# A change to a kernel

A Trainium2 kernel in Tile for eight cores. Each change is traced through the code before it is run; then its result is given, and at the end why.

## The inputs

From the reference program:

~~~python
kernel_name = 'mk_adj_resnorm_d2_adj_512_8be6e3'
def setup_float32(seed: int = 0):
    np.random.seed(seed)
    _w = jnp.asarray
    def _rec_inputs():
        import jax
        import jax.numpy as jnp
        _gk = jax.random.key(0)
        x = -0.001547 + 1.001 * jax.random.normal(jax.random.fold_in(_gk, 1), (128, 128, 512), jnp.float32)
        _w = (1.0 + jnp.arange(128, dtype=jnp.float32)) ** -0.5
        _w = _w / _w.mean()
        _pij = jnp.clip(0.125 * _w[:, None] * _w[None, :], 0.0, 1.0)
        _a = jax.random.uniform(jax.random.fold_in(_gk, 2), (128, 128)) < _pij
        _a = jnp.logical_or(_a, jnp.swapaxes(_a, -1, -2))
        _a = jnp.logical_or(_a, jnp.eye(128, dtype=bool))
        _af = _a.astype(jnp.float32)
        _af = _af * jax.random.uniform(jax.random.fold_in(_gk, 3), (128, 128), jnp.float32, 0.05, 0.237401)
        adj = _af
        return x, adj
    x, adj = _rec_inputs()
    def _L0_gnn_setup():
        import jax, jax.numpy as jnp
        import numpy as np
        key = jax.random.key(0)
        k1, k2, k3, k4 = jax.random.split(key, 4)
        B, D, N = (4, 128, 512)
        scale = 1.0 / np.sqrt(2 * D)
        x = jax.random.normal(k1, (B, D, N), dtype=jnp.float32)
        W1 = jax.random.normal(k2, (D, D), dtype=jnp.float32) * scale
        W2 = jax.random.normal(k3, (D, D), dtype=jnp.float32) * scale
        b = jax.random.normal(k4, (D,), dtype=jnp.float32) * scale
        return {'x': x, 'W1': W1, 'W2': W2, 'b': b}
    _L0_gnn_all = _L0_gnn_setup()
    _L0_gnn_in = {k: v for k, v in _L0_gnn_all.items() if k in ('b', )}
    del _L0_gnn_all
    def _L1_gnn_setup():
        import jax, jax.numpy as jnp
        import numpy as np
        B, N, D, H = (16, 1025, 512, 8)
        LN_EPS = 1e-05
        def _make_mask(key, n):
            n_proto = n - 1
            adj = jax.random.bernoulli(key, 0.03, (n_proto, n_proto)).astype(jnp.float32)
            adj = jnp.clip(adj + adj.T + jnp.eye(n_proto, dtype=jnp.float32), 0.0, 1.0)
            mask = jnp.zeros((n, n), dtype=jnp.float32)
            mask = mask.at[0, :].set(1.0).at[:, 0].set(1.0)
            mask = mask.at[1:, 1:].set(adj)
            return mask
        key = jax.random.key(0)
        ks = jax.random.split(key, 7)
        s = 1.0 / np.sqrt(D)
        return {'x': jax.random.normal(ks[0], (B, N, D), dtype=jnp.float32), 'w_qkv': jax.random.uniform(ks[1], (D, 3 * D), dtype=jnp.float32, minval=-s, maxval=s), 'w_proj': jax.random.uniform(ks[2], (D, D), dtype=jnp.float32, minval=-s, maxval=s), 'b_proj': jnp.zeros((D,), dtype=jnp.float32), 'ln_gamma': jnp.ones((D,), dtype=jnp.float32), 'ln_beta': jnp.zeros((D,), dtype=jnp.float32), 'attn_mask': _make_mask(ks[3], N)}
    _L1_gnn_all = _L1_gnn_setup()
    _L1_gnn_in = {k: v for k, v in _L1_gnn_all.items() if k in ('w_qkv', 'w_proj', 'b_proj', 'ln_gamma', 'ln_beta', )}
    del _L1_gnn_all
    return {
        "x": x,
        "adj": adj,
        "L0_gnn_b": _L0_gnn_in["b"],
        "L1_gnn_w_qkv": _L1_gnn_in["w_qkv"],
        "L1_gnn_w_proj": _L1_gnn_in["w_proj"],
        "L1_gnn_b_proj": _L1_gnn_in["b_proj"],
        "L1_gnn_ln_gamma": _L1_gnn_in["ln_gamma"],
        "L1_gnn_ln_beta": _L1_gnn_in["ln_beta"],
    }
def setup_inputs():
    return {k: jnp.asarray(v).astype(jnp.bfloat16) for k, v in setup_float32(0).items()}
~~~

## The kernel

This version passes the check below.

~~~python
import concourse.bass as bass
import concourse.tile as tile
from concourse import mybir
from concourse.libnrt import PhysicalAddress, fabric_of
from concourse.masks import make_identity
N_CORES = 8
NODE = 128
BPC = 16
NP = BPC // 2
CHUNKS = [2] * 4 + [1] * 8
T = 128
D = 512
H = 8
HD = 64
EPS = 1e-5
NEG = -1e30
GRAM_MAX = (74 / 64) ** 4
WV_MAX = 512.0
BF = mybir.dt.bfloat16
F32 = mybir.dt.float32
ACTF = mybir.ActivationFunctionType
ALU = mybir.AluOpType
AX = mybir.AxisListType
ENG = mybir.EngineType
def input_shard_spec():
    return {"x": (("core_a", "core_b", "hbm"), None, None)}
def kernel(tc, ins, outs):
    nc = tc.nc
    x = ins["x"]
    adj = ins["adj"]
    w_qkv = ins["L1_gnn_w_qkv"]
    w_proj = ins["L1_gnn_w_proj"]
    b_proj = ins["L1_gnn_b_proj"]
    gamma = ins["L1_gnn_ln_gamma"]
    beta = ins["L1_gnn_ln_beta"]
    out = outs[0]
    out_v = out.rearrange("(r b) n d -> n r b d", r=N_CORES)
    x_v = x.rearrange("b n d -> n b d")
    fabric = fabric_of("TRN2")
    phys_of = {PhysicalAddress.from_phys(k).to_logical(): k for k in range(NODE)}
    from contextlib import ExitStack
    with ExitStack() as es:
        pool = lambda name, bufs, **kw: es.enter_context(tc.tile_pool(name=name, bufs=bufs, **kw))
        const = pool("const", 1)
        keep = pool("keep", 1)
        work = pool("work", 2)
        small = pool("small", 4)
        PS = bass.MemoryType.PSUM
        ps_t = pool("ps_t", 1, space=PS)
        ps_mm = pool("ps_mm", 3, space=PS)
        ps_s = pool("ps_s", 2, space=PS)
        ps_o = pool("ps_o", 1, space=PS)
        land = const.tile([128, N_CORES - 1, BPC, D], BF, name="land")
        nc.scalar.preload_act_table_set("natural_log_exp_and_others")
        wqkv = const.tile([128, 4, 3 * D], BF, name="wqkv")
        wv_ = w_qkv.rearrange("(k p) f -> p k f", p=128)
        adj_t = const.tile([128, 128], BF, name="adj_t")
        wp = const.tile([128, 4, D], BF, name="wp")
        bp_bc = const.tile([128, D], BF, name="bp_bc")
        g_bc = const.tile([128, D], BF, name="g_bc")
        be_bc = const.tile([128, D], BF, name="be_bc")
        xs = [keep.tile([128, 2, D], BF, name=f"x{p}") for p in range(NP)]
        def load_x(p):
            nc.sync.dma_start(out=xs[p][:], in_=x_v[:, 2 * p:2 * p + 2, :])
        def load_w(c):
            fs = slice(c * D, (c + 1) * D)
            nc.sync.dma_start(out=wqkv[:, :, fs], in_=wv_[:, :, fs])
        load_x(0)
        nc.scalar.dma_start(out=adj_t[:], in_=adj[:, :])
        load_w(0)
        load_w(1)
        load_w(2)
        load_x(1)
        nc.sync.dma_start(out=be_bc[:], in_=beta[None, :].to_broadcast([128, D]))
        load_x(2)
        nc.sync.dma_start(out=wp[:], in_=w_proj.rearrange("(k p) f -> p k f", p=128))
        load_x(3)
        for t, src in ((bp_bc, b_proj), (g_bc, gamma)):
            nc.sync.dma_start(out=t[:], in_=src[None, :].to_broadcast([128, D]))
        for p in range(4, NP):
            load_x(p)
        ident = const.tile([128, 128], BF, name="ident")
        make_identity(nc, ident[:])
        mneg = const.tile([128, 4, 128], BF, name="mneg")
        m01 = const.tile([128, 4, 128], BF, name="m01")
        def mask_transpose():
            tpa = ps_mm.tile([128, 4, 128], BF, name="mm")
            nc.tensor.transpose(tpa[:, 0, :], adj_t[:], ident[:])
            return tpa
        def make_m01(tpa):
            for j in range(4):
                nc.vector.tensor_scalar(out=m01[:, j, :], in0=tpa[:, 0, :], scalar1=0.0, scalar2=None,
                                        op0=ALU.not_equal)
        def make_mneg():
            for j in range(4):
                nc.vector.tensor_scalar(out=mneg[:, j, :], in0=adj_t[:], scalar1=0.0, scalar2=NEG,
                                        op0=ALU.is_equal, op1=ALU.mult)
        def warm_up(n):
            ps = ps_s.tile([128, 4, 128], F32, name="s")
            for i in range(n):
                nc.tensor.matmul(ps[:, i % 4, :], lhsT=ident[:], rhs=ident[:], start=True, stop=True)
        eps_t = const.tile([128, 1], F32, name="eps_t")
        nc.vector.memset(eps_t[:], EPS)
        ones = const.tile([1, 128], BF, name="ones")
        nc.vector.memset(ones[:], 1.0)
        def mean_var(src, mv):
            st = small.tile([128, 6], F32, name="st")
            nc.vector.bn_stats(out=st[:], in_=src)
            nc.vector.bn_aggr(out=mv, in_=st[:])
        def rstd(var, k, tag, scale=1.0):
            rs = small.tile([128, k], F32, name=f"rs_{tag}")
            nc.scalar.activation(out=rs[:], in_=var, func=ACTF.Ln, bias=eps_t[:], scale=scale)
            nc.scalar.activation(out=rs[:], in_=rs[:], func=ACTF.Exp, scale=-0.5)
            return rs
        def stats(src, tag):
            mv = small.tile([128, 2], F32, name=f"mv_{tag}")
            mean_var(src, mv[:])
            return mv, rstd(mv[:, 1:2], 1, tag)
        x1s, xTs, qks, vs = {}, {}, {}, {}
        st1 = {}
        def ln1_stats(p):
            mv = small.tile([128, 2, 2], F32, name="mv_1")
            for u in range(2):
                mean_var(xs[p][:, u, :], mv[:, u, :])
            st1[p] = mv
        def ln1_rstd(p):
            st1[p] = st1[p], rstd(st1[p][:, :, 1], 2, "1")
        def ln1_norm(p):
            mv, rs = st1[p]
            for u in range(2):
                x1 = work.tile([128, D], BF, name="x1", bufs=8)
                nc.vector.tensor_scalar(out=x1[:], in0=xs[p][:, u, :], scalar1=mv[:, u, 0:1],
                                        scalar2=rs[:, u:u + 1], op0=ALU.subtract, op1=ALU.mult)
                x1s[2 * p + u] = x1
        def add_beta(b):
            nc.gpsimd.tensor_tensor(out=xs[b // 2][:, b % 2, :], in0=x1s[b][:], in1=be_bc[:], op=ALU.add)
        psum = {}
        def x_transpose(b, early=False):
            tp = (ps_mm if early else ps_t).tile([128, 4, 128], BF, name="mm" if early else "tp")
            for k in range(4):
                nc.tensor.transpose(tp[:, k, :], x1s[b][:, k * 128:(k + 1) * 128], ident[:])
            psum["xT", b] = tp
        def x_copy(b):
            xT = work.tile([128, 4, T], BF, name="xT", bufs=5)
            nc.vector.tensor_copy(xT[:], psum.pop(("xT", b))[:])
            xTs[b] = xT
        def qk_mm(b, c):
            ps = ps_mm.tile([128, 4, T], F32, name="mm")
            for j in range(4):
                m = 4 * c + j
                for k in range(4):
                    nc.tensor.matmul(ps[:, j, :], lhsT=wqkv[:, k, m * 128:(m + 1) * 128],
                                     rhs=xTs[b][:, k, :], start=(k == 0), stop=(k == 3))
            psum["qk", b, c] = ps
        def qk_copy(b, c, copy=nc.scalar.copy):
            if c == 0:
                qks[b] = work.tile([128, 8, T], BF, name="qk", bufs=5)
            copy(out=qks[b][:, 4 * c:4 * c + 4, :], in_=psum.pop(("qk", b, c))[:])
        def v_mm(b):
            ps = ps_mm.tile([128, D], F32, name="mm")
            for k in range(4):
                nc.tensor.matmul(ps[:], lhsT=xTs[b][:, k, :],
                                 rhs=wqkv[:, k, 2 * D:3 * D], start=(k == 0), stop=(k == 3))
            psum["v", b] = ps
        def v_copy(b):
            v = work.tile([128, H, HD + 1], BF, name="v", bufs=4)
            nc.gpsimd.memset(v[:, :, HD:HD + 1], 1.0)
            nc.scalar.copy(out=v[:, :, 0:HD], in_=psum.pop(("v", b))[:].rearrange("p (h d) -> p h d", h=H))
            vs[b] = v
        ets, obs, oTs = {}, {}, {}
        def scores(b, pe_mask=False):
            qk = qks[b]
            ss = [ps_s.tile([128, 4, 128], F32, name="s") for _ in range(2)]
            if pe_mask:
                for par in range(2):
                    nc.tensor.matmul(ss[par][:], lhsT=ident[:], rhs=mneg[:], start=True, stop=False)
            for j in range(4):
                for par in range(2):
                    lo = par * HD
                    nc.tensor.matmul(ss[par][:, j, :], lhsT=qk[lo:lo + HD, 4 + j, :],
                                     rhs=qk[lo:lo + HD, j, :], start=not pe_mask,
                                     stop=not pe_mask or j == 3)
            psum["s", b] = ss
            ets[b] = [None, None]
        def exp(b, par):
            if ("s", b) in psum:
                e = work.tile([128, 4, 128], BF, name="e", bufs=4)
                nc.scalar.activation(out=e[:], in_=psum["s", b][par][:], func=ACTF.Exp, scale=HD ** -0.5)
                ets[b][par] = e
        def mask(b, par):
            if ("s", b) in psum:
                e = ets[b][par]
                nc.gpsimd.tensor_tensor(out=e[:], in0=e[:], in1=m01[:], op=ALU.mult)
        def scores_safe(b, pe_mask=False):
            qk = qks[b]
            ets[b] = []
            for par in range(2):
                lo = par * HD
                sc = ps_s.tile([128, 4, 128], F32, name="s")
                nc.tensor.matmul(sc[:], lhsT=ident[:], rhs=mneg[:], start=True, stop=False)
                for j in range(4):
                    nc.tensor.matmul(sc[:, j, :], lhsT=qk[lo:lo + HD, j, :],
                                     rhs=qk[lo:lo + HD, 4 + j, :], start=False, stop=(j == 3))
                nmx = small.tile([128, 4], F32, name="nmx")
                nc.vector.tensor_reduce(out=nmx[:], in_=sc[:], axis=AX.X, op=ALU.max)
                nc.vector.tensor_scalar(out=nmx[:], in0=nmx[:], scalar1=-(HD ** -0.5), scalar2=None,
                                        op0=ALU.mult)
                e = work.tile([128, 4, 128], BF, name="e", bufs=4)
                for j in range(4):
                    nc.scalar.activation(out=e[:, j, :], in_=sc[:, j, :], func=ACTF.Exp,
                                         bias=nmx[:, j:j + 1], scale=HD ** -0.5)
                tp = ps_t.tile([128, 4, 128], BF, name="tp")
                for j in range(4):
                    nc.tensor.transpose(tp[:, j, :], e[:, j, :], ident[:])
                nc.vector.tensor_copy(e[:], tp[:])
                ets[b].append(e)
        def attn_v(b):
            o = ps_o.tile([128, 2, 512], F32, name="o")
            ov = o[:, :, 0:4 * (HD + 1)].rearrange("p a (j d) -> p a j d", d=HD + 1)
            for par in range(2):
                for j in range(4):
                    nc.tensor.matmul(ov[:, par, j, :], lhsT=ets[b][par][:, j, :], rhs=vs[b][:, 2 * j + par, :],
                                     start=True, stop=True)
            psum["o", b] = ov
        def o_norm(b):
            ov = psum.pop(("o", b))
            ob = work.tile([128, 4, 2, HD], BF, name="ob")
            rc = small.tile([128, 2, 4], F32, name="rc")
            nc.vector.reciprocal(out=rc[:], in_=ov[:, :, :, HD])
            nc.vector.tensor_tensor(out=ob[:].rearrange("p j a d -> p a j d"), in0=ov[:, :, :, 0:HD],
                                    in1=rc[:].unsqueeze(3).to_broadcast([128, 2, 4, HD]), op=ALU.mult)
            obs[b] = ob
        def o_transpose(b):
            tp = ps_t.tile([128, 4, 128], BF, name="tp")
            for k in range(4):
                nc.tensor.transpose(tp[:, k, :], obs[b][:, k, :, :].rearrange("p a d -> p (a d)"), ident[:])
            psum["oT", b] = tp
        def o_copy(b):
            oT = work.tile([128, 4, 128], BF, name="oT")
            nc.scalar.copy(out=oT[:], in_=psum.pop(("oT", b))[:])
            oTs[b] = oT
        def center_proj():
            mu = small.tile([128, 5], F32, name="mu")
            nc.vector.tensor_reduce(out=mu[:, 0:4], in_=wp[:], axis=AX.X, op=ALU.add)
            nc.vector.tensor_reduce(out=mu[:, 4:5], in_=bp_bc[:], axis=AX.X, op=ALU.add)
            nc.vector.tensor_scalar(out=mu[:], in0=mu[:], scalar1=1.0 / D, scalar2=None, op0=ALU.mult)
            for k in range(4):
                nc.vector.tensor_scalar(out=wp[:, k, :], in0=wp[:, k, :], scalar1=mu[:, k:k + 1], scalar2=None,
                                        op0=ALU.subtract)
            nc.vector.tensor_scalar(out=bp_bc[:], in0=bp_bc[:], scalar1=mu[:, 4:5], scalar2=None,
                                    op0=ALU.subtract)
        st = {}
        def proj_mm(b, fused=False):
            ps = ps_mm.tile([128, D], F32, name="mm")
            if fused:
                nc.tensor.matmul(ps[:], lhsT=ones[:], rhs=bp_bc[0:1, :], start=True, stop=False)
            for k in range(4):
                nc.tensor.matmul(ps[:], lhsT=oTs[b][:, k, :], rhs=wp[:, k, :], start=(k == 0 and not fused),
                                 stop=(k == 3))
            psum["p", b] = ps
        def o1_add(b):
            o1 = work.tile([128, D], BF, name="o1")
            nc.vector.tensor_tensor(out=o1[:], in0=psum.pop(("p", b))[:], in1=bp_bc[:], op=ALU.add)
            st["o1", b] = o1
        def o1_of(b):
            return st["o1", b] if ("o1", b) in st else psum["p", b]
        def o1_square(b):
            n = work.tile([128, D], BF, name="n")
            sq = small.tile([128, 1], F32, name="sq")
            nc.scalar.activation(out=n[:], in_=o1_of(b)[:], func=ACTF.Square, accum_out=sq[:])
            st["n", b], st["sq", b] = n, sq
        def s1_add(b):
            eng = nc.gpsimd if ("o1", b) in st else nc.vector
            s1 = work.tile([128, D], BF, name="s1")
            eng.tensor_tensor(out=s1[:], in0=o1_of(b)[:], in1=xs[b // 2][:, b % 2, :], op=ALU.add)
            st["s1", b] = s1
        def rstd2(b):
            st["r2", b] = rstd(st["sq", b][:], 1, "2", scale=1.0 / D)
        def n_scale(b):
            n, rs = st["n", b], st["r2", b]
            if ("o1", b) in st:
                nc.vector.tensor_scalar(out=n[:], in0=o1_of(b)[:], scalar1=rs[:], scalar2=None, op0=ALU.mult)
            else:
                nc.scalar.activation(out=n[:], in_=o1_of(b)[:], func=ACTF.Copy, scale=rs[:])
        def n_gamma(b):
            n = st["n", b]
            nc.vector.tensor_tensor(out=n[:], in0=n[:], in1=g_bc[:], op=ALU.mult)
        def y_stats(b):
            n = st["n", b]
            nc.vector.tensor_tensor(out=n[:], in0=n[:], in1=st["s1", b][:], op=ALU.add)
            mv = small.tile([128, 2], F32, name="mv_3")
            mean_var(n[:], mv[:])
            st["mv", b] = mv
        def rstd3(b):
            st["r3", b] = rstd(st["mv", b][:, 1:2], 1, "3")
        def out_norm(b):
            nc.vector.tensor_scalar(out=xs[b // 2][:, b % 2, :], in0=st["n", b][:], scalar1=st["mv", b][:, 0:1],
                                    scalar2=st["r3", b][:], op0=ALU.subtract, op1=ALU.mult)
        def gather(c, b0, nb, ot):
            cs = slice(b0, b0 + nb)
            for arm in tc.SwitchCoreId([ENG.Pool, ENG.SP], n=NODE):
                r = arm.logical % N_CORES
                base = arm.logical - r
                dst = PhysicalAddress.from_phys(phys_of[base])
                m = lambda pa: fabric.reachable_engines(pa.rid, pa.se_id, dst.rid, dst.se_id)
                if r:
                    cc.remote_dma(land[:, r - 1, cs, :], ot, remote_sem=cc.sems[c],
                                  pid=dst.pnc, routing_id=dst.rid, dma_engine_mask=m(arm.pa))
                else:
                    if c == 0:
                        cc.wait_entry_barrier(synchronizes=[land[:]])
                    total = sum(m(PhysicalAddress.from_phys(phys_of[base + q])).bit_count()
                                for q in range(1, N_CORES))
                    cc.wait_inc(cc.sems[c], total, acquire=[land[:, :, cs, :]])
                    for b in range(b0, b0 + nb):
                        nc.sync.dma_start(out=out_v[:, 1:, b, :], in_=land[:, :, b, :])
                    nc.sync.dma_start(out=out_v[:, 0, cs, :], in_=ot)
        gram = [const.tile([128, 4, 128], BF, name=f"gram{c}") for c in range(2)]
        halves = const.tile([128, 3], F32, name="halves")
        wv_sq = const.tile([128, 4], F32, name="wv_sq")
        def gram_of(c):
            ps = ps_s.tile([128, 4, 128], F32, name="s")
            for j in range(4):
                for k in range(4):
                    w = wqkv[:, k, c * D + j * 128:c * D + (j + 1) * 128]
                    nc.tensor.matmul(ps[:, j, :], lhsT=w, rhs=w, start=(k == 0), stop=(k == 3))
            for lo in (0, HD):
                nc.vector.tensor_copy(gram[c][lo:lo + HD, :, lo:lo + HD], ps[lo:lo + HD, :, lo:lo + HD])
        def guard_init():
            for c in range(2):
                nc.gpsimd.memset(gram[c][:], 0.0)
            nc.gpsimd.memset(halves[:], 0.0)
            nc.gpsimd.memset(halves[0:HD, 0:1], 1.0)
            nc.gpsimd.memset(halves[HD:128, 1:2], 1.0)
            nc.gpsimd.memset(halves[:, 2:3], GRAM_MAX / WV_MAX)
        def wv_squares():
            for k in range(4):
                junk = work.tile([128, D], BF, name="n")
                nc.scalar.activation(out=junk[:], in_=wqkv[:, k, 2 * D:3 * D], func=ACTF.Square,
                                     accum_out=wv_sq[:, k:k + 1])
        def guard_flag():
            ps = ps_s.tile([128, 4, 128], F32, name="s")
            for j in range(4):
                nc.tensor.matmul(ps[:, j, :], lhsT=gram[0][:, j, :], rhs=gram[1][:, j, :], start=True, stop=True)
            sq = work.tile([128, 4, 128], BF, name="e", bufs=4)
            nc.scalar.activation(out=sq[:], in_=ps[:], func=ACTF.Square)
            return sq
        def guard_end(sq):
            part = small.tile([128, 4], F32, name="part")
            nc.vector.tensor_reduce(out=part[:], in_=sq[:], axis=AX.X, op=ALU.add)
            return part
        def guard_last(part):
            ps = ps_s.tile([128, 512], F32, name="s")
            for c in range(2):
                nc.tensor.matmul(ps[0:1, 4 * c:4 * c + 4], lhsT=halves[:, c:c + 1], rhs=part[:], start=True, stop=True)
            for k in range(4):
                nc.tensor.matmul(ps[0:1, 8:9], lhsT=halves[:, 2:3], rhs=wv_sq[:, k:k + 1], start=(k == 0), stop=(k == 3))
            worst = small.tile([1, 1], F32, name="worst")
            nc.vector.tensor_reduce(out=worst[:], in_=ps[0:1, 0:9], axis=AX.X, op=ALU.max)
            flag = const.tile([1, 1], mybir.dt.int32, name="flag")
            nc.vector.tensor_scalar(out=flag[:], in0=worst[:], scalar1=GRAM_MAX, scalar2=None,
                                    op0=ALU.is_le)
            return flag
        chunk_of = [(c, i, n) for c, n in enumerate(CHUNKS) for i in range(n)]
        def send(b):
            c, i, n = chunk_of[b]
            if i == n - 1:
                b0 = b - n + 1
                gather(c, b0, n, xs[b // 2][:, b0 % 2:b0 % 2 + n, :])
        def pipeline(scores_of):
            for t in range(BPC - 2):
                lag = t - 2
                scores_of(t)
                if t >= 1:
                    o_norm(t - 1)
                if lag >= 1:
                    send(lag - 1)
                exp(t, 0)
                if lag >= 0:
                    o1_add(lag)
                mask(t, 0)
                qk_mm(t + 2, 0)
                if lag >= 0:
                    o1_square(lag)
                if t + 4 < BPC:
                    if t % 2 == 0:
                        ln1_stats(t // 2 + 2)
                if t % 2 == 1 and t + 3 < BPC:
                    ln1_norm(t // 2 + 2)
                exp(t, 1)
                if t >= 1:
                    o_transpose(t - 1)
                if lag >= 0:
                    s1_add(lag)
                mask(t, 1)
                if lag >= 0:
                    rstd2(lag)
                qk_copy(t + 2, 0)
                if t >= 1:
                    o_copy(t - 1)
                qk_mm(t + 2, 1)
                if lag >= 0:
                    n_scale(lag)
                    n_gamma(lag)
                if t + 3 < BPC:
                    x_transpose(t + 3)
                    x_copy(t + 3)
                if lag >= 0:
                    y_stats(lag)
                qk_copy(t + 2, 1)
                v_mm(t + 1)
                if t % 2 == 0 and t + 4 < BPC:
                    ln1_rstd(t // 2 + 2)
                if t >= 1:
                    proj_mm(t - 1)
                if lag >= 0:
                    rstd3(lag)
                v_copy(t + 1)
                if lag >= 0:
                    out_norm(lag)
                add_beta(t + 2)
                attn_v(t)
                if t == 0:
                    center_proj()
            b = BPC - 2
            scores_of(b, True)
            o_norm(b - 1)
            send(b - 3)
            exp(b, 0)
            o1_add(b - 2)
            o1_square(b - 2)
            exp(b, 1)
            o_transpose(b - 1)
            s1_add(b - 2)
            rstd2(b - 2)
            o_copy(b - 1)
            scores_of(b + 1, True)
            n_scale(b - 2)
            n_gamma(b - 2)
            v_mm(b + 1)
            exp(b + 1, 0)
            y_stats(b - 2)
            exp(b + 1, 1)
            attn_v(b)
            o_norm(b)
            proj_mm(b - 1)
            v_copy(b + 1)
            rstd3(b - 2)
            o_transpose(b)
            out_norm(b - 2)
            send(b - 2)
            o_copy(b)
            o1_add(b - 1)
            attn_v(b + 1)
            o1_square(b - 1)
            s1_add(b - 1)
            o_norm(b + 1)
            proj_mm(b, True)
            rstd2(b - 1)
            o_transpose(b + 1)
            o_copy(b + 1)
            n_scale(b - 1)
            n_gamma(b - 1)
            o1_square(b)
            s1_add(b)
            proj_mm(b + 1, True)
            y_stats(b - 1)
            rstd2(b)
            n_scale(b)
            rstd3(b - 1)
            n_gamma(b)
            out_norm(b - 1)
            send(b - 1)
            y_stats(b)
            o1_square(b + 1)
            s1_add(b + 1)
            rstd2(b + 1)
            n_scale(b + 1)
            rstd3(b)
            n_gamma(b + 1)
            out_norm(b)
            send(b)
            y_stats(b + 1)
            rstd3(b + 1)
            out_norm(b + 1)
            send(b + 1)
        def arm(scores_of):
            nonlocal cc
            with tc.collective(replica_groups=[list(range(N_CORES))], shared_outs=[land[:]],
                               sems=len(CHUNKS)) as cc:
                with tc.manual_schedule(engines={ENG.PE, ENG.DVE, ENG.Activation, ENG.Pool}):
                    pipeline(scores_of)
        cc = None
        guard_init()
        with tc.manual_schedule(engines={ENG.PE, ENG.DVE, ENG.Activation}):
            warm_up(28)
            ln1_stats(0)
            ln1_rstd(0)
            ln1_norm(0)
            tpa = mask_transpose()
            x_transpose(0, True)
            x_copy(0)
            gram_of(0)
            make_m01(tpa)
            x_transpose(1, True)
            x_copy(1)
            qk_mm(0, 0)
            qk_copy(0, 0)
            wv_squares()
            gram_of(1)
            qk_mm(0, 1)
            qk_copy(0, 1)
            sq = guard_flag()
            qk_mm(1, 0)
            qk_copy(1, 0)
            v_mm(0)
            v_copy(0)
            ln1_stats(1)
            ln1_rstd(1)
            part = guard_end(sq)
            ln1_norm(1)
            qk_mm(1, 1)
            qk_copy(1, 1)
            flag = guard_last(part)
            x_transpose(2, True)
            x_copy(2)
            add_beta(0)
            add_beta(1)
        state = (x1s, xTs, qks, vs)
        saved = [dict(d) for d in state]
        fast = nc.values_load(flag[0:1, 0:1], min_val=0, max_val=1)
        with tc.If(fast) as cmp:
            nc.vector.tensor_scalar(out=mneg[:], in0=m01[:], scalar1=-NEG, scalar2=NEG, op0=ALU.mult, op1=ALU.add)
            arm(scores)
        for d, o in zip(state, saved):
            d.clear()
            d.update(o)
        for d in (psum, st, ets, obs, oTs):
            d.clear()
        with cmp.Else():
            make_mneg()
            arm(scores_safe)
~~~

## The check

Each version is built for the chip and then run in the instruction-level simulator with its race detector on. The run must end, and the outputs must be finite and agree with the reference within bounds. A version can fail by a data race, a semaphore race, a deadlock, NaN or inf, wrong values, a read of memory that it has not written, or a refusal by the build. The simulator fills memory that was never written with NaN and refuses most reads of bytes that still belong to an earlier tile. Tile gives a tile its slot at its first write; tiles of one tag take their slots in the order in which the code first writes them, while other ready work may be reordered; a deadlock over slots is found when the kernel is built.

## Change 1, to the kernel above

~~~diff
--- before.py
+++ after.py
@@ -371,33 +371,30 @@
             for t in range(BPC - 2):
                 lag = t - 2
                 scores_of(t)
+                if lag >= 0:
+                    o1_add(lag)
+                    o1_square(lag)
+                    s1_add(lag)
                 if t >= 1:
                     o_norm(t - 1)
-                if lag >= 1:
-                    send(lag - 1)
                 exp(t, 0)
-                if lag >= 0:
-                    o1_add(lag)
                 mask(t, 0)
                 qk_mm(t + 2, 0)
-                if lag >= 0:
-                    o1_square(lag)
-                if t + 4 < BPC:
-                    if t % 2 == 0:
-                        ln1_stats(t // 2 + 2)
+                if lag >= 1:
+                    out_norm(lag - 1)
+                    send(lag - 1)
+                if t % 2 == 0 and t + 4 < BPC:
+                    ln1_stats(t // 2 + 2)
                 if t % 2 == 1 and t + 3 < BPC:
                     ln1_norm(t // 2 + 2)
                 exp(t, 1)
+                mask(t, 1)
                 if t >= 1:
                     o_transpose(t - 1)
-                if lag >= 0:
-                    s1_add(lag)
-                mask(t, 1)
+                    o_copy(t - 1)
                 if lag >= 0:
                     rstd2(lag)
                 qk_copy(t + 2, 0)
-                if t >= 1:
-                    o_copy(t - 1)
                 qk_mm(t + 2, 1)
                 if lag >= 0:
                     n_scale(lag)
@@ -416,25 +413,24 @@
                 if lag >= 0:
                     rstd3(lag)
                 v_copy(t + 1)
-                if lag >= 0:
-                    out_norm(lag)
                 add_beta(t + 2)
                 attn_v(t)
                 if t == 0:
                     center_proj()
             b = BPC - 2
             scores_of(b, True)
-            o_norm(b - 1)
-            send(b - 3)
-            exp(b, 0)
             o1_add(b - 2)
             o1_square(b - 2)
+            s1_add(b - 2)
+            o_norm(b - 1)
+            exp(b, 0)
             exp(b, 1)
+            out_norm(b - 3)
+            send(b - 3)
             o_transpose(b - 1)
-            s1_add(b - 2)
-            rstd2(b - 2)
             o_copy(b - 1)
             scores_of(b + 1, True)
+            rstd2(b - 2)
             n_scale(b - 2)
             n_gamma(b - 2)
             v_mm(b + 1)
@@ -446,36 +442,36 @@
             proj_mm(b - 1)
             v_copy(b + 1)
             rstd3(b - 2)
+            attn_v(b + 1)
+            o1_add(b - 1)
             o_transpose(b)
             out_norm(b - 2)
             send(b - 2)
             o_copy(b)
-            o1_add(b - 1)
-            attn_v(b + 1)
             o1_square(b - 1)
             s1_add(b - 1)
             o_norm(b + 1)
             proj_mm(b, True)
             rstd2(b - 1)
             o_transpose(b + 1)
-            o_copy(b + 1)
             n_scale(b - 1)
             n_gamma(b - 1)
+            o_copy(b + 1)
+            y_stats(b - 1)
             o1_square(b)
             s1_add(b)
             proj_mm(b + 1, True)
-            y_stats(b - 1)
             rstd2(b)
             n_scale(b)
             rstd3(b - 1)
             n_gamma(b)
             out_norm(b - 1)
             send(b - 1)
+            o1_square(b + 1)
+            rstd2(b + 1)
             y_stats(b)
-            o1_square(b + 1)
+            n_scale(b + 1)
             s1_add(b + 1)
-            rstd2(b + 1)
-            n_scale(b + 1)
             rstd3(b)
             n_gamma(b + 1)
             out_norm(b)
~~~

### Trace

1. Hunks in order.
 - Loop head: `o1_add`, `o1_square` and `s1_add` move directly behind `scores_of(t)`. They touch tag "mm" (3 banks) and tags "o1", "n" and "s1" (2 slots each).
 - Loop middle: `out_norm(lag - 1)` runs one trip later, just before `send(lag - 1)`. `mask(t, 1)` and `o_copy(t - 1)` move up (Pool, "tp", "oT").
 - Loop end: `out_norm(lag)` goes.
 - Tail, first part: `out_norm(b - 3)` is added; `s1_add(b - 2)` moves up and `rstd2(b - 2)` moves behind `scores_of(b + 1, True)`.
 - Tail, second part: `attn_v(b + 1)` precedes `o_transpose(b)`; `o_copy(b + 1)`, `y_stats(b - 1)` and the work on b + 1 shift.

2. Is every out_norm still traced once, before its send? Trip t=2 has lag 0 and makes n(0), mv(0) and r3(0) with no out_norm. Trip 3 (lag 1) runs `out_norm(0)`; trip 4 runs `out_norm(1)` and then sends chunk 0, batches 0 and 1. Trip 13 (lag 11) runs `out_norm(10)`. The tail, b=14, calls 11, 12, 13, 14 and 15 in order, each before its send. The keys "mv" and "r3" exist by then: `rstd3(11)` is in trip 13. None is lost or doubled.

3. Does the longer life of n exhaust two slots? At trip t, `o1_square(lag)` first writes n(lag) while n(lag-1) still awaits out_norm. n(lag-2) was released by `out_norm(lag - 2)` in trip t-1. For t=5: n(3) is new, n(2) is live, and n(1) was released in trip 4. Exactly two are live.
 In the tail n(12) needs n(10), released in trip 13. n(13) needs n(11), released by `out_norm(b - 3)`, which precedes `o1_square(b - 1)`. n(14) needs n(12), released by `out_norm(b - 2)`. n(15) needs n(13), released by `out_norm(b - 1)` just above. mv_3 and rs_3 have four slots. This closes.

4. Can the "mm" ring stall? Trip t writes qk(t+2,0), qk(t+2,1), v(t+1), proj(t-1). Three banks mean v(t+1) needs proj(t-2) drained by `o1_add(lag)`, now earlier on DVE. proj(t-1) needs `qk_copy(t + 2, 0)`. On ACT that copy sits behind `o_copy(t - 1)` and `rstd2(lag)`. o_copy needs `o_transpose(t - 1)`, which PE issues after qk_mm(t+2,0) and which needs o_norm(t-1), earlier on DVE. None of these waits on the later qk or proj. The tail writes v15, proj13, proj14, proj15: these need qk(15,1) and v14 copied, proj12 drained by o1_add(12), and v15 copied before proj15. All are traced earlier.

5. Cycle among DVE, ACT and Pool in a trip? o1_square on ACT waits for o1_add, which waits for proj_mm of trip t-1. s1_add on Pool waits only for o1_add and an s1 slot freed by an earlier y_stats. `out_norm(lag - 1)` on DVE waits for rstd3 of trip t-1. Pool's send waits for that out_norm, and mask(t,1) follows the send; DVE reaches out_norm without mask(t,1), which only attn_v(t) needs. Core 0's wait depends on peers, and the peers' arms show no wait on core 0's later work. No cycle.

6. Does moving `attn_v(b + 1)` break tag "o" (one slot)? It needs o(14) read by `o_norm(b)`, earlier on DVE, plus v_copy(15) and exp(15), earlier on ACT. "tp" has one slot: o_transpose(14) needs o_copy(13); o_transpose(15) needs `o_copy(b)`, traced before it. `o_copy(b + 1)` still precedes `proj_mm(b + 1, True)`, its reader. Closed.

7. End of tail, where proj is fused and ACT and DVE both read the PSUM bank. ACT: n_scale(14), rstd3(13), o1_square(15), rstd2(15), n_scale(15), rstd3(14). DVE: n_gamma(14), out_norm(13), y_stats(14), s1_add(15), n_gamma(15). o1_square(15) waits for out_norm(13), which waits for rstd3(13), earlier on ACT. s1_add(15) may wait for n_scale(15), because Tile serializes same-bank accesses by two engines; the Trainium skill's PSUM page makes even two reads collide. n_scale(15) needs no later DVE work. s1(15) reuses s1(13), released by y_stats(13). No loop.

8. Else arm: scores_safe uses "tp" and "e". At scores_safe(15), o_copy(13) has freed tp and attn_v(13) has freed two "e" slots. rstd2(12) now follows its exps, which depend on DVE reductions placed before `n_scale(b - 2)`. It closes.

9. xs bytes: `s1_add(b)` reads xs before out_norm(b) overwrites that half; add_beta(b) was traced trips earlier. A two-batch send follows both halves' out_norm, and singles use disjoint halves.

10. No fault was found. The riskiest new access is n(lag)'s first write while n(lag-1) is still live, closed by `out_norm(lag - 1)` one trip before the slot is next needed. The forecast is a pass.

Verdict before the run: it passes the check (chance of passing: 90 in 100).

### Result

The version passed the check.

## Why change 1 passed

A near version deadlocked:

~~~text
concourse.bass_interp.DeadlockException: Deadlock detected!
Tile tp_7688 (needed by I-7689, InstMatmult from kernel.py::214) is waiting for a slot of tag 'tp' (without tag= or offset=, a tile's tag is its name) of pool 'ps_t' (bufs=1); all of that tag's slots are held by tp_7669.
If the tiles on a line above must be live at the same time, raise bufs= for their tag or give some of them another tag.
Core 0, ins I-7690, InstMatmult from kernel.py::214 deadlocked waiting for instruction I-7689, InstMatmult from kernel.py::214 to start in instruction I-7690
[cut]
~~~

From that version to this one:

~~~diff
--- before.py
+++ after.py
@@ -429,6 +429,6 @@
             send(b - 3)
             o_transpose(b - 1)
+            o_copy(b - 1)
             scores_of(b + 1, True)
-            o_copy(b - 1)
             rstd2(b - 2)
             n_scale(b - 2)
~~~

The riskiest place is the tail's `scores_of(b + 1, True)`, in the Else arm. There it is `scores_safe`, which takes a tile of tag "tp" for its transposes. That tag has one slot (`ps_t = pool("ps_t", 1, space=PS)`), taken just before by `o_transpose(b - 1)`; only the read in `o_copy(b - 1)` frees it. The code puts `o_copy(b - 1)` ahead of `scores_of(b + 1, True)`.

The near version traced it behind. PE, DVE and ACT are under `tc.manual_schedule`, so they keep the traced order. The first half's transpose on PE waits for "tp"; `o_copy(b - 1)` on ACT stands behind the second half's exps; those need score matmuls that PE issues after that transpose. That is a cycle.

The message fits: `tp_7688` wants tag 'tp', bufs=1, held by `tp_7669`. Line 214, counted from the kernel's first line, is the transpose in `scores_safe`; the "tp" tile taken last before the tail's call is `o_transpose(b - 1)`'s, and moving that tile's read alone ends the deadlock. The If arm's `scores` uses no "tp".

The deciding rule, the read that frees a one-slot tag must not stand, on its engine, behind work that depends on that tag's next first write, comes from the code and the message. Tile finds such a deadlock while building, so the near version gives no program. A run of this version on a chip: not run.

The trace in hindsight. The forecast was right. Step 8 decided it: "o_copy(13) has freed tp" before `scores_safe(15)`. It did not spell out the ACT and PE loop that the reverse order makes, and step 10 named `n` as the riskiest access, while the tag that blocks the near version is "tp". Step 6's "o_transpose(14) needs o_copy(13)" gives the If arm only: in the Else arm the "tp" tile just ahead is the second of `scores_safe(15)`, freed by its DVE copy, traced earlier.

Step 5 is false in "waits only for o1_add and an s1 slot": `s1_add` also reads `xs`, which `add_beta(lag)` on Pool wrote four trips earlier (before the loop for batches 0 and 1), so the conclusion stands. Its "Core 0's wait depends on peers" rested on a guess about `cc.wait_inc`: that executes nothing by default, and later accesses to the acquired `land` parts wait.

The other counts hold on recount, the "n" and "mm" rings among them. The pass settles, for the simulator, the doubts over slots and bank order.

To carry over. When a hand-ordered change moves a copy that frees a one-slot PSUM tag, check for each engine that it still precedes the next first write of that tag, in both arms of an If that run different helpers under the same call.
